# A change to a kernel

A Trainium2 kernel in raw Bass. Each change is traced through the code before it is run; then its result is given, and at the end why.

## The inputs

From the reference program:

~~~python
kernel_name = 'mk_flamingo_gated_d1_seqx_r8_e6acc1'
~~~

The reference program's inputs, by name, type and shape:

~~~text
x: float32 [16, 56, 128]
ctx_1024: float32 [16, 1500, 128]
mask_BxS2_bf1: bool [16, 1500]
g_xattn: float32 [1]
g_ffn: float32 [1]
L0_xattn_ln1_s: float32 [128]
L0_xattn_ln1_b: float32 [128]
L0_xattn_lnc_s: float32 [128]
L0_xattn_lnc_b: float32 [128]
L0_xattn_Wq: float32 [128, 1024]
L0_xattn_Wkv: float32 [128, 2048]
L0_xattn_null_kv: float32 [2, 64]
L0_xattn_Wo: float32 [1024, 128]
L0_xattn_lno_s: float32 [128]
L0_xattn_lno_b: float32 [128]
L0_ffn_wr: float32 [128, 8]
L0_ffn_br: float32 [8]
L0_ffn_w1: float32 [8, 128, 512]
L0_ffn_b1: float32 [8, 512]
L0_ffn_w2: float32 [8, 512, 128]
L0_ffn_b2: float32 [8, 128]
~~~

## The kernel

This version passes the check below. Parts that the changes do not touch are left out, as marked.

~~~python
import concourse.bass as bass
from concourse import mybir
from contextlib import ExitStack
def gated_cross_attention_moe_kernel(nc, x, ctx, mask, cols, rows, Wq, Wkv, Wo, wr, w1, b1, w2, b2,
                                     ident_f32, ident_f16, out):
    fp32, fp16 = mybir.dt.float32, mybir.dt.float16
    ALU = mybir.AluOpType
    ACT = mybir.ActivationFunctionType
    AX = mybir.AxisListType.X
    B, NQ, D = x.shape
    NKEY = ctx.shape[1]
    INNER = Wq.shape[1]
    H = 16
    DH = INNER // H
    NP = H // 2
    E, _, F = w1.shape
    FC = F // 128
    NC = 12
    CK = NKEY // NC
    R = H * NQ
    HR = R // 2
    RT = R // 128
    KB = NKEY // 3
    NMX = 3 * RT
    TT = 2 * NQ
    NT = B // 2
    NTOK = B * NQ
    GT = NT // 2
    NG = 2
    GTOK = GT * TT
    HC = NC // 2
    PB = 4
    ATT_SCALE = float(H) ** -0.5
    W_SCALE = 64.0
    SHIFT = 10 * 0.6931471805599453
    MASKED = 60000.0
    MASK_BIAS = 1.0e37
    TP = CK + 1
# ... lines 39 to 41 left out
    r_dram = nc.dram_tensor("r_scratch", (2, R), fp32, kind="Internal").ap()
    es = ExitStack()
    with es:
        def sb(name, shape, dt=fp32):
            return es.enter_context(nc.sbuf_tensor(name, shape, dt))
        def sem(name):
            return es.enter_context(nc.semaphore(name))
# ... lines 49 to 54 left out
        qh = sb("qh", [D, 2, R], fp16)
        ql = sb("ql", [D, 2, R], fp16)
        PP = sb("PP", [128, 2, PB, R], fp16)
# ... lines 58 to 68 left out
        M = sb("M", [D, H, D])
# ... lines 70 to 88 left out
        T = sb("T", [D, D])
# ... lines 90 to 96 left out
        nvrep = sb("nvrep", [128, TT])
        NVb = sb("NVb", [TT, D])
        early = sb("early", [128, 3 * INNER])
        Wq_s = early[:, 0:INNER]
        Wkv_s = early[:, INNER:3 * INNER]
        NH = 2 * FC * GTOK
        gh = early[:, 0:NH // 2].bitcast(fp16).rearrange("p (a f n) -> p a f n", a=2, f=FC)
        gl = [v[:, :, :].rearrange("p h d -> p (h d)")[:, 0:NH // 2].rearrange("p (f n) -> p f n", f=FC)
              for v in (Gh, Gl)]
        Wo_s = sb("Wo_s", [128, NP, D])
# ... lines 107 to 120 left out
        wr_s = sb("wr_s", [D, E])
        b1_s = sb("b1_s", [E * FC, 128])
        b1T = sb("b1T", [128, E * FC])
        b2_s = sb("b2_s", [E, D])
        sc = sb("sc", [TT, NT, E])
# ... lines 126 to 137 left out
        S = es.enter_context(nc.psum_tensor("S", [128, 4, 512], fp32))
        A = es.enter_context(nc.psum_tensor("A", [128, 2, 512], fp32))
        X = es.enter_context(nc.psum_tensor("X", [128, 2, 512], fp32))
        Xh = X[:, :, :].bitcast(fp16)
        XT = [Xh[:, i, 0:HC * TP].rearrange("p (c k) -> p c k", k=TP) for i in range(2)]
# ... lines 143 to 173 left out
        m_ready = sem("m_ready")
        m_copied = sem("m_copied")
        c0_var = sem("c0_var")
        c0_rs = sem("c0_rs")
        z0_done = sem("z0_done")
        nv_ready = sem("nv_ready")
        x1_done = sem("x1_done")
        x8_stats = sem("x8_stats")
# ... lines 182 to 196 left out
        qlo_done = sem("qlo_done")
        null_done = sem("null_done")
# ... lines 199 to 204 left out
        mt_ready = sem("mt_ready")
        slot_done = sem("slot_done")
# ... lines 207 to 217 left out
        tanh_done = sem("tanh_done")
        b1_ready = sem("b1_ready")
        b1_copied = sem("b1_copied")
        sc_ready = sem("sc_ready")
        sc_copied = sem("sc_copied")
# ... lines 223 to 237 left out
            def __init__(self, s, wait_ge):
                self.sem, self.wait_ge, self.base, self.n = s, wait_ge, 0, 0
            def wait(self):
                self.wait_ge(self.sem, self.base + self.n)
            def link(self, ins):
                ins.then_inc(self.sem, 1)
                self.n += 1
                self.wait()
        def waiter(eng, gate):
            def wait_ge(s, value):
                eng.wait_ge(s, value)
                if not isinstance(value, int):
                    eng.sem_inc(gate, 1)
            return wait_ge
        def ahead(b, c):
            return (b, c + 2) if c + 2 < NC else (b + 1, c + 2 - NC)
        Y_PE, Y_DVE, X1_DVE, XT_PE, XT_ACT = 7, 11, 20, 22, 26
        EXPERTS_SPLIT = {0: (0, 1), 1: (2, 3), B - 2: (4, 5), B - 1: (6, 7)}
        EXPERTS_LOADED = {0: (2, 3), 1: (4, 5), B - 2: (6, 7)}
        def flags(b):
            return dict(main=b >= 0, prep=b + 1 < B, znext=b + 2 < B, load=b + 3 < B,
                        tail=b >= 1, b_ge2=b >= 2, y=b >= 2 and b % 2 == 0, t0y=b >= 3 and b % 2 == 1,
                        prev=b >= 0, wexp=EXPERTS_SPLIT.get(b, ()), wload=EXPERTS_LOADED.get(b, ()),
                        group=b == B - 1)
        STEADY = [flags(4), flags(5)]
        for f_ in STEADY:
            f_["load"] = True
        def iterate(eng, body, last):
            for b in (-1, 0, 1):
                body(b, b % 2, flags(b))
            with eng.Fori(2, last - 1, 2) as i:
                body(i, 0, STEADY[0])
                body(i + 1, 1, STEADY[1])
            for b in range(last, B):
                body(b, b % 2, flags(b))
# ... lines 273 to 287 left out
            def load_expert(e):
                if e >= 2:
                    sp.wait_ge(wsplit, e - 1)
                sp.dma_start(wst[:, e % 2, 0, :], w1[e]).then_inc(ld_we[e % 2], 16)
                sp.dma_start(wst[:, e % 2, 1, :].rearrange("p (f d) -> p f d", d=D),
                             w2[e].rearrange("(f p) d -> p f d", p=128)).then_inc(ld_we[e % 2], 16)
# ... lines 294 to 296 left out
            def move_null(n):
                wait_ge(null_done, 2 * n + 2)
                sp.dma_start(null7[:, :], nullrow[0:1, :].rearrange("o (r t) -> o r t", t=RT)).then_inc(null_in, 16)
            def body(b, p, f):
                if f["load"]:
                    wait_ge(zc_done, b + 2)
                    wait_ge(stats_done, b + 2)
                    sp.dma_start(raw[:, 1 - p], ctx_v[b + 3]).then_inc(ld_ctx[1 - p], 16)
                if f["tail"]:
                    wait_ge(a_copied, b)
                    if f["b_ge2"]:
                        wait_ge(r_done, b - 1)
                    sp.dma_start(S7[:, :], Af[0:1, :].rearrange("o (r t) -> o r t", t=RT)).then_inc(s7_in, 16)
                if f["tail"]:
                    wait_ge(r_done, b)
                    sp.dma_start(r_dram[0, :].rearrange("(r t) -> r t", t=RT), R7[:, :]).then_inc(r_out, 16)
                    wait_ge(r_out, 16 * b)
                    if f["b_ge2"]:
                        wait_ge(an_done, b - 1)
                    sp.dma_start(Rb[:, :], r_dram[0:1, :].partition_broadcast(128)).then_inc(rb_in, 16)
                if f["znext"]:
                    wait_ge(t7_done, b + 2)
                    move_null(b + 2)
                for e in f["wload"]:
                    load_expert(e)
# ... lines 322 to 337 left out
        def _(pool):
            wait_ge = waiter(pool, pool_gate)
            ch = Chain(pool_step, wait_ge)
            def ln_small(s, m, r, t1, t2, eps, done=None, gain=1.0):
                n = m.shape[1]
                ch.link(pool.tensor_tensor(t1, s[:, :, 1], s[:, :, 4], ALU.add))
                ch.link(pool.tensor_scalar(m, t1, 0.5, 0.0, ALU.mult, ALU.add))
                ch.link(pool.tensor_tensor(t1, s[:, :, 1], s[:, :, 4], ALU.subtract))
                ch.link(pool.tensor_tensor(t2, t1, t1, ALU.mult))
                ch.link(pool.tensor_scalar(t1, t2, D / 4.0, float(D) * eps, ALU.mult, ALU.add))
                ch.link(pool.tensor_tensor(t2, s[:, :, 2], s[:, :, 5], ALU.add))
                ch.link(pool.tensor_tensor(t2, t1, t2, ALU.add))
                ch.link(pool.tensor_scalar(t1, t2, gain / D, 0.0, ALU.mult, ALU.add))
                ins = pool.tensor_tensor(r, t1, mhalf[0:m.shape[0], 0:n], ALU.pow)
                ins.then_inc(done, 1) if done else ch.link(ins)
            def wide(v):
                return v.unsqueeze(2).broadcast_to([CK, NC, D])
            def znorm():
                ln_small(st[:, :, :], mu[:, :], rs[:, :], tmp1[:, :], tmp2[:, :], 1e-6)
            def centre(p):
                ins = pool.tensor_tensor(zf[:, :, :], raw[:, p], wide(mu[:, :]), ALU.subtract)
                ins.then_inc(zc_done, 1)
                return ins
            def scale():
                ch.link(pool.tensor_tensor(zf[:, :, :], zf[:, :, :], wide(rs[:, :]), ALU.mult))
            def split(n, p, c0, done, hi_done=None):
                cols = mcol[:, n, c0:c0 + HC] if isinstance(n, int) else \
                    mcol[:, :, :].rearrange("p b c -> p (b c)")[:, bass.ds(n * NC + c0, HC)]
                ch.link(pool.tensor_copy(zh[:, p, c0:c0 + HC, 0], cols))
                hi, lo, z = zh[:, p, c0:c0 + HC, 1:D], zl[:, p, c0:c0 + HC, 1:D], zf[:, c0:c0 + HC, 1:D]
                ins = pool.tensor_scalar(hi, z, 1.0, 0.0, ALU.mult, ALU.add)
                if hi_done:
                    ins.then_inc(hi_done, 1)
                    wait_ge(hi_done, n + 1)
                else:
                    ch.link(ins)
                pool.tensor_tensor(lo, z, hi, ALU.subtract).then_inc(done, 1)
            def split_expert(e):
                w = wst[:, e % 2]
                pool.wait_ge(ld_we[e % 2], 32 * (e // 2 + 1))
                ch.link(pool.tensor_scalar(w, w, W_SCALE, 0.0, ALU.mult, ALU.add))
                ch.link(pool.tensor_scalar(wh[:, e], w, 1.0, 0.0, ALU.mult, ALU.add))
                pool.tensor_tensor(wl[:, e], w, wh[:, e], ALU.subtract).then_inc(wsplit, 1)
# ... lines 381 to 389 left out
            def ln_tiles(i, eps, n, gain=1.0):
                pool.wait_ge(x8_stats, i + 1)
                ln_small(st8[:, 0:n, :], mu8[:, 0:n], rs8[:, 0:n], t81[:, 0:n], t82[:, 0:n], eps, x8_small, gain)
# ... lines 393 to 396 left out
            def halves(i, cs):
                pool.wait_ge(xt_copied, i + 1)
                ch.link(pool.tensor_scalar(xTh[:, cs], xT[:, cs], 1.0, 0.0, ALU.mult, ALU.add))
                pool.tensor_tensor(xTl[:, cs], xT[:, cs], xTh[:, cs], ALU.subtract).then_inc(xhl_done, 1)
# ... lines 401 to 406 left out
            def body(b, p, f):
                if f["prep"] and f["main"]:
                    if f["tail"]:
                        wait_ge(pv_done, NC * b)
                        wait_ge(e_done, NC * b)
                    split(b + 1, 1 - p, HC, split2_done, split2h_done)
                    rows = mbias[:, b + 1, :] if isinstance(b, int) else \
                        mbias[:, :, :].rearrange("p b c -> p (b c)")[:, bass.ds((b + 1) * NC, NC)]
                    pool.tensor_copy(mb[:, 1 - p, :], rows).then_inc(mb_done, 1)
                if f["znext"]:
                    wait_ge(stats_done, b + 3)
                    znorm()
                    wait_ge(split2_done, b + 2)
                    centre(p)
                    wait_ge(zc_done, b + 3)
                    scale()
                    if f["main"]:
                        wait_ge(pv_done, NC * b + HC)
                    split(b + 2, p, 0, split1_done)
                if f["group"]:
                    ln_tiles(1, 1e-6, GT)
                    ln_tiles(2, 1e-5, GT)
                if f["tail"]:
                    wait_ge(rb_in, 16 * b)
                    if f["b_ge2"] and p == 1:
                        wait_ge(y_ready, b - 1)
                    pool.tensor_tensor(An[:, :, 1 - p, :], Af[:, :].rearrange("d (h n) -> d h n", n=NQ),
                                       Rb[:, :].rearrange("d (h n) -> d h n", n=NQ), ALU.mult).then_inc(an_done, 1)
                for e in f["wexp"]:
                    split_expert(e)
            LN_STEPS = 9
            PER = 1 + LN_STEPS + 1 + 2
            for b in (-1, 0, 1):
                body(b, b % 2, flags(b))
            n0 = ch.n
            with pool.Fori(2, B - 3, 2) as i:
                ch.base, ch.n = PER * i - 2 * PER + n0, 0
                body(i, 0, STEADY[0])
                assert ch.n == PER
                body(i + 1, 1, STEADY[1])
                assert ch.n == 2 * PER
            ch.base, ch.n = 0, n0 + (B - 4) * PER
            for b in (B - 2, B - 1):
                body(b, b % 2, flags(b))
            b = B
            wait_ge(rb_in, 16 * b)
            pool.tensor_tensor(An[:, :, 1, :], Af[:, :].rearrange("d (h n) -> d h n", n=NQ),
                               Rb[:, :].rearrange("d (h n) -> d h n", n=NQ), ALU.mult).then_inc(an_done, 1)
            ln_tiles(3, 1e-6, GT)
            pool.wait_ge(x8_small, 4)
            ts = slice(GT, NT)
            y, x1, xn1 = y_s[:, ts, :], x_s[:, ts, :], xn[:, ts, :]
            def tiles(v):
                return v.unsqueeze(2).broadcast_to([TT, GT, D])
            def features(v):
                return v.unsqueeze(1).broadcast_to([TT, GT, D])
            pool.wait_ge(tanh_done, 1)
            ch.link(pool.tensor_tensor(y, y, tiles(mu8[:, 0:GT]), ALU.subtract))
            ch.link(pool.tensor_tensor(y, y, tiles(rs8[:, 0:GT]), ALU.mult))
            ch.link(pool.tensor_tensor(y, y, features(lno_s), ALU.mult))
            ch.link(pool.tensor_tensor(y, y, features(lno_b), ALU.add))
            ch.link(pool.tensor_tensor(y, y, tiles(gates[:, 0:1].broadcast_to([TT, GT])), ALU.mult))
            pool.tensor_tensor(x1, x1, y, ALU.add).then_inc(x1_done, 1)
            ln_tiles(4, 1e-5, GT)
            pool.wait_ge(x8_small, 5)
            ch.link(pool.tensor_tensor(xn1, x1, tiles(mu8[:, 0:GT]), ALU.subtract))
            pool.tensor_tensor(xn1, xn1, tiles(rs8[:, 0:GT]), ALU.mult).then_inc(xt_in, 1)
            halves(3, slice(GTOK, NTOK))
        @block.scalar
        def _(act):
            act.dma_start(cols_s[:, :], cols).then_inc(ld_cols, 16)
            act.dma_start(idf[:, :], ident_f32).then_inc(ld_idf, 16)
            act.dma_start(idh[:, :], ident_f16).then_inc(ld_idh, 16)
            for s in range(6):
                dst = (WqT, WkT, WvT)[s // 2]
                act.wait_ge(wt_ready, s + 1)
                act.activation(dst[:, 4 * (s % 2):4 * (s % 2) + 4, :].rearrange("p t d -> p (t d)"),
                               X[:, s % 2, :], ACT.Copy, scale=ATT_SCALE * W_SCALE if s < 2 else 1.0).then_inc(wt_copied, 1)
            def xt_copy(i, scale, bias):
                act.wait_ge(xt_ready, i + 1)
                act.activation(xT[:, (i % 2) * GTOK:(i % 2 + 1) * GTOK], (A[:, i] if i < 2 else X[:, 1])[:, 0:GTOK],
                               ACT.Identity, scale=scale, bias=bias).then_inc(xt_copied, 1)
            act.wait_ge(ld_cols, 16)
            xt_copy(0, ln1_s, ln1_b)
            xt_copy(1, ln1_s, ln1_b)
            for s in range(4):
                h0 = 8 * (s // 2) + s % 2
                act.wait_ge(g_ready, s + 1)
                act.activation(Gh[:, h0:h0 + 7:2, :], S[:, s, :].rearrange("p (t d) -> p t d", d=D),
                               ACT.Copy).then_inc(ghi_done, 1)
            def exps(b, c, p, between=None):
                k = c % PB
                s = S[0:CK, 2 * (c % 2):2 * (c % 2) + 2, 0:HR]
                act.wait_ge(sim_done, NC * b + c + 1)
                if not (isinstance(b, int) and NC * b + c < PB):
                    act.wait_ge(pv_done, NC * b + c + 1 - PB)
                if c == 0:
                    act.wait_ge(mb_done, b + 1)
                act.activation(s, s, ACT.Exp, bias=mb[:, p, c:c + 1]).then_inc(e_done, 1)
                if between:
                    between()
                act.wait_ge(e_done, NC * b + c + 1)
                act.activation(Ph[:, k, :].rearrange("p (a r) -> p a r", a=2), s, ACT.Copy).then_inc(hi_done, 1)
            def value_copy(k):
                h0 = 8 * (k // 2) + k % 2
                act.wait_ge(m_ready, k + 1)
                act.activation(M[:, h0:h0 + 7:2, :], A[:, k % 2, :].rearrange("p (t d) -> p t d", d=D),
                               ACT.Copy).then_inc(m_copied, 1)
            def zt_copy(nb, p, j):
                dst, done = ((zTh, zth_copied), (zTl, ztl_copied))[j % 2]
                c0 = HC * CK * (j // 2)
                act.wait_ge(zt_ready, 4 * nb + j + 1)
                act.activation(dst[:, p, c0:c0 + HC * CK].rearrange("p (c k) -> p c k", k=CK),
                               XT[j % 2][:, :, 0:CK], ACT.Copy).then_inc(done, 1)
            def queries(n, p, j):
                query_hi(n, p, j, X[:, j, 0:HR])
                if j == 0:
                    act.wait_ge(null_in, 16 * n)
                null_scores(j, X[0:1, j, 0:HR])
            def query_hi(n, p, j, bank):
                act.wait_ge(q_ready, 2 * n + j + 1)
                act.activation(qh[:, p, j * HR:(j + 1) * HR], bank, ACT.Identity,
                               scale=rowmask[:, 0:1], bias=rowbias[:, 0:1]).then_inc(qhi_done, 1)
            def null_scores(j, row):
                act.activation(nullrow[0:1, j * HR:(j + 1) * HR], row, ACT.Copy, scale=-1.0 / W_SCALE).then_inc(null_done, 1)
            def body(b, p, f):
                nb, np_ = b + 1, 1 - p
                def between(c):
                    return c >= 10 and f["znext"] and f["main"] and (f["y"] or c == 11)
                for c in range(NC):
                    if (f["main"] and c + 2 < NC) or (f["prep"] and c + 2 >= NC):
                        exps(*ahead(b, c), p if c + 2 < NC else np_,
                             (lambda: shifts(nb, np_)) if c == 9 and f["main"] and f["prep"] else
                             (lambda j=c - 10: queries(b + 2, p, j)) if between(c) else None)
                    if c >= 10 and f["znext"] and not between(c):
                        queries(b + 2, p, c - 10)
                    if f["group"] and c == 9:
                        xt_copy(2, 1.0, 0.0)
                    if c == 9 and f["prep"] and not f["main"]:
                        shifts(nb, np_)
            def shifts(nb, np_):
                act.wait_ge(mt_ready, nb + 1)
                act.activation(qh[0:1, np_, :].rearrange("o (r t) -> o r t", t=RT),
                               X[0:1, :, :].rearrange("o a r -> o (a r)")[:, 0:R]
                               .rearrange("o (t r) -> o r t", t=RT), ACT.Copy).then_inc(slot_done, 1)
                act.wait_ge(t7_done, nb + 1)
                act.activation(P07[:, np_, :], t7[:, :], ACT.Exp).then_inc(p0_done, 1)
            value_copy(0)
            for j in range(4):
                zt_copy(0, 0, j)
            for j in range(2):
                query_hi(0, 0, j, S[:, 2 + j, 0:HR])
            for j in range(2):
                null_scores(j, S[0:1, 2 + j, 0:HR])
            for k in range(1, 4):
                value_copy(k)
            act.wait_ge(ld_f, 16 * 4)
            act.activation(gates, gates, ACT.Tanh).then_inc(tanh_done, 1)
            body(-1, 1, flags(-1))
            act.wait_ge(nv_ready, 1)
            act.activation(NVb[:, :], A[0:TT, 0, 0:D], ACT.Copy).then_inc(m_copied, 1)
            act.wait_ge(b1_ready, 1)
            act.activation(b1T[:, :], A[:, 1, 0:E * FC], ACT.Copy).then_inc(b1_copied, 1)
            for b in (0, 1):
                body(b, b % 2, flags(b))
            with act.Fori(2, B - 3, 2) as i:
                body(i, 0, STEADY[0])
                body(i + 1, 1, STEADY[1])
            body(B - 2, 0, flags(B - 2))
            body(B - 1, 1, flags(B - 1))
            def hidden(g):
                n, f = divmod(g, FC)
                s = S[:, g % 4, 0:GTOK]
                act.wait_ge(h_ready, g + 1)
                act.activation(s, s, ACT.Gelu, scale=1.0 / W_SCALE,
                               bias=b1T[:, FC * (n % E) + f:FC * (n % E) + f + 1]).then_inc(gf_done, 1)
                act.wait_ge(gf_done, g + 1)
                if n >= 2:
                    act.wait_ge(ye_ready, GT * (n - 1))
                act.activation(gh[:, n % 2, f, :], s, ACT.Copy).then_inc(gh_done, 1)
            def one_hot_copy(g):
                act.wait_ge(ohT_ready, g + 1)
                act.activation(onehT[:, g * GT:(g + 1) * GT, :].rearrange("e t n -> e (t n)"), X[0:E, 1, 0:GTOK],
                               ACT.Copy).then_inc(ohT_copied, 1)
            def bias2_copy(g):
                act.wait_ge(b2_ready, g + 1)
                if g:
                    act.wait_ge(moe_fin, g)
                act.activation(b2s[:, :, :].rearrange("p t d -> p (t d)"), X[0:TT, 1, :], ACT.Copy).then_inc(b2_copied, 1)
            for g in range(NG * E * FC):
                if g == 5:
                    one_hot_copy(0)
                if g == 7:
                    bias2_copy(0)
                if g == XT_ACT:
                    xt_copy(3, 1.0, 0.0)
                if g == 39:
                    one_hot_copy(1)
                if g == 46:
                    bias2_copy(1)
                hidden(g)
        @block.vector
        def _(dve):
            ch = Chain(dve_step, dve.wait_ge)
            def stats(dst, src, n, done):
                for c in range(n):
                    ins = dve.bn_stats(dst[:, c, :], src[:, c, :])
                ins.then_inc(done, 1)
            def wide8(v, n=NT):
                return v.unsqueeze(2).broadcast_to([TT, n, D])
            def wide12(v):
                return v.unsqueeze(2).broadcast_to([CK, NC, D])
            def apply_norm(i, dst, src, n, done):
                dve.wait_ge(x8_small, i + 1)
                ch.link(dve.tensor_tensor(dst, src, wide8(mu8[:, 0:n], n), ALU.subtract))
                ins = dve.tensor_tensor(dst, dst, wide8(rs8[:, 0:n], n), ALU.mult)
                ch.link(ins) if done is None else ins.then_inc(done, 1)
            def build_t():
                dve.wait_ge(const_ready, 1)
                dve.wait_ge(ld_cols, 16)
                dve.wait_ge(ld_idf, 16)
                ch.link(dve.tensor_scalar(T[:, :], idf[:, :], lnc_s, None, ALU.mult))
                ch.link(dve.tensor_scalar(T[0:1, :], T[0:1, :], 0.0, lnc_s[0:1, :], ALU.mult, ALU.subtract))
                ch.link(dve.tensor_copy(T[:, 0:1], lnc_b))
                dve.tensor_copy(nvrep[:, :], nv_c.broadcast_to([128, TT])).then_inc(t_ready, 1)
            def mask_columns():
                dve.wait_ge(ld_m, 16)
                ch.link(dve.tensor_copy(maskf[:, :, :], mask_s[:, :, :]))
                ch.link(dve.tensor_scalar(mbias[:, :, :], maskf[:, :, :], 1.0, MASK_BIAS, ALU.subtract, ALU.mult))
                dve.tensor_scalar(mcol[:, :, :], maskf[:, :, :], 1.0 - MASKED, MASKED, ALU.mult,
                                  ALU.add).then_inc(mask_ready, 1)
            def g_low(s):
                h0 = 8 * (s // 2) + s % 2
                dve.wait_ge(ghi_done, s + 1)
                dve.tensor_tensor(Gl[:, h0:h0 + 7:2, :], S[:, s, :].rearrange("p (t d) -> p t d", d=D),
                                  Gh[:, h0:h0 + 7:2, :], ALU.subtract).then_inc(glo_done, 1)
            def halves_hi(i):
                cs = slice((i % 2) * GTOK, (i % 2 + 1) * GTOK)
                dve.wait_ge(xt_copied, i + 1)
                ch.link(dve.tensor_copy(xTh[:, cs], xT[:, cs]))
            def halves_lo(i):
                cs = slice((i % 2) * GTOK, (i % 2 + 1) * GTOK)
                dve.tensor_tensor(xTl[:, cs], xT[:, cs], xTh[:, cs], ALU.subtract).then_inc(xhl_done, 1)
            dve.wait_ge(ld_x, 16)
            stats(st8, x_s, NT, x8_stats)
            build_t()
            dve.wait_ge(ld_ctx[0], 16)
            stats(st, raw[:, 0], NC, stats_done)
            dve.wait_ge(stats_done, 1)
            ch.link(dve.tensor_tensor(tmp1[:, :], st[:, :, 1], st[:, :, 4], ALU.subtract))
            ch.link(dve.tensor_tensor(tmp2[:, :], tmp1[:, :], tmp1[:, :], ALU.mult))
            ch.link(dve.tensor_scalar(tmp1[:, :], tmp2[:, :], D / 4.0, D * 1e-6, ALU.mult, ALU.add))
            ch.link(dve.tensor_tensor(tmp2[:, :], st[:, :, 2], st[:, :, 5], ALU.add))
            ch.link(dve.tensor_tensor(tmp2[:, :], tmp1[:, :], tmp2[:, :], ALU.add))
            dve.tensor_scalar(tmp1[:, :], tmp2[:, :], 1.0 / D, None, ALU.mult).then_inc(c0_var, 1)
            ch.link(dve.tensor_tensor(mu[:, :], st[:, :, 1], st[:, :, 4], ALU.add))
            ch.link(dve.tensor_scalar(mu[:, :], mu[:, :], 0.5, None, ALU.mult))
            apply_norm(0, xn[:, :, :], x_s[:, :, :], NT, xt_in)
            dve.wait_ge(wt_copied, 4)
            dve.tensor_scalar(WkT[:, :, 0], WkT[:, :, 0], -1.0, nk_c, ALU.mult, ALU.add).then_inc(fold_k, 1)
            dve.tensor_tensor(zf[:, :, :], raw[:, 0], wide12(mu[:, :]), ALU.subtract).then_inc(zc_done, 1)
            mask_columns()
            dve.wait_ge(wt_copied, 6)
            dve.tensor_scalar(WvT[:, :, 0], WvT[:, :, 0], nv_c, None, ALU.subtract).then_inc(fold_v, 1)
            dve.wait_ge(zc_done, 1)
            dve.wait_ge(c0_rs, 1)
            dve.tensor_tensor(zf[:, :, :], zf[:, :, :], wide12(rs[:, :]), ALU.mult).then_inc(z0_done, 1)
            dve.wait_ge(z0_done, 1)
            dve.wait_ge(mask_ready, 1)
            ch.link(dve.tensor_copy(zh[:, 0, 0:HC, 0], mcol[:, 0, 0:HC]))
            ch.link(dve.tensor_copy(zh[:, 0, 0:HC, 1:D], zf[:, 0:HC, 1:D]))
            dve.tensor_tensor(zl[:, 0, 0:HC, 1:D], zf[:, 0:HC, 1:D], zh[:, 0, 0:HC, 1:D],
                              ALU.subtract).then_inc(split1_done, 1)
# ... lines 680 to 688 left out
                if step == 0:
                    dve.wait_ge(x8_small, 2 * g + 2)
                    ch.link(dve.tensor_tensor(y, y, wide8(mu8[:, 0:GT], GT), ALU.subtract))
                if step == 1:
                    ch.link(dve.tensor_tensor(y, y, wide8(rs8[:, 0:GT], GT), ALU.mult))
                if step == 2:
                    ch.link(dve.tensor_tensor(y, y, lno_s.unsqueeze(1).broadcast_to([TT, GT, D]), ALU.mult))
                if step == 3:
                    ch.link(dve.tensor_tensor(y, y, lno_b.unsqueeze(1).broadcast_to([TT, GT, D]), ALU.add))
                if step == 4:
                    dve.wait_ge(tanh_done, 1)
                    ch.link(dve.scalar_tensor_tensor(x_s[:, ts, :], y, gates[:, 0:1], x_s[:, ts, :], ALU.mult, ALU.add))
                if step == 5:
                    stats(st8, x_s[:, ts, :], GT, x8_stats)
            def tokens(g, step):
                ts = slice(g * GT, (g + 1) * GT)
                if step == 0:
                    dve.wait_ge(x8_small, 2 * g + 3)
                    ch.link(dve.tensor_tensor(xn[:, ts, :], x_s[:, ts, :], wide8(mu8[:, 0:GT], GT), ALU.subtract))
                else:
                    dve.tensor_tensor(xn[:, ts, :], xn[:, ts, :], wide8(rs8[:, 0:GT], GT), ALU.mult).then_inc(xt_in, 1)
            def route(g, step):
                ts = slice(g * GT, (g + 1) * GT)
                scg, eq, oh = sc[:, ts, :], eqm[:, ts, :], oneh[:, ts, :]
                erow_w = erow[:, :].unsqueeze(1).broadcast_to([TT, GT, E])
                if step == 0:
                    dve.wait_ge(sc_ready, g + 1)
                    dve.tensor_tensor(scg, X[0:TT, 1, 0:GT * E].rearrange("p (t e) -> p t e", e=E),
                                      br_r.unsqueeze(1).broadcast_to([TT, GT, E]), ALU.add).then_inc(sc_copied, 1)
                    dve.wait_ge(sc_copied, g + 1)
                    ch.link(dve.reduce_max(scm[:, ts], scg, AX))
                    ch.link(dve.tensor_tensor(eq, scg, scm[:, ts].unsqueeze(2).broadcast_to([TT, GT, E]), ALU.is_equal))
                else:
                    ch.link(dve.tensor_tensor(eq, eq, erow_w, ALU.mult))
                    ch.link(dve.tensor_reduce(esel[:, ts], eq, AX, ALU.min))
                    ch.link(dve.tensor_tensor(oh, erow_w, esel[:, ts].unsqueeze(2).broadcast_to([TT, GT, E]), ALU.is_equal))
                    dve.tensor_scalar(onehs[:, ts, :], oh, 1.0 / W_SCALE, None, ALU.mult).then_inc(oneh_done, 1)
            def sub(b, c):
                k = c % PB
                dve.wait_ge(hi_done, NC * b + c + 1)
                dve.tensor_tensor(Pl[:, k, :].rearrange("p (a r) -> p a r", a=2),
                                  S[0:CK, 2 * (c % 2):2 * (c % 2) + 2, 0:HR],
                                  Ph[:, k, :].rearrange("p (a r) -> p a r", a=2), ALU.subtract).then_inc(lo_done, 1)
            def reciprocals(b):
                dve.wait_ge(s7_in, 16 * (b + 1))
                dve.wait_ge(p0_done, b + 1)
                pb = b_par[0]
                ch.link(dve.tensor_tensor(tot7[:, :], S7[:, :], P07[:, pb, :], ALU.add))
                dve.reciprocal(R7[:, :], tot7[:, :]).then_inc(r_done, 1)
            b_par = [0]
            def take_y(b, bank):
                dve.wait_ge(y_ready, b)
                dst = y_s[:, :, :].rearrange("p t d -> p (t d)")
                lo_ = (b - 2) * (D // 2)
                v = dst[:, lo_:lo_ + D] if isinstance(b, int) else dst[:, bass.ds(lo_, D)]
                dve.tensor_tensor(v, X[0:TT, bank, 0:D], NVb[:, :], ALU.add).then_inc(y_done, 2)
            def queries(n, p, j, banks=X):
                dve.wait_ge(null_done, 2 * n + j + 1)
                dve.scalar_tensor_tensor(ql[:, p, j * HR:(j + 1) * HR], banks[:, j, 0:HR], rowmask[:, 0:1],
                                         qh[:, p, j * HR:(j + 1) * HR], ALU.mult,
                                         ALU.subtract).then_inc(qlo_done, 1)
            def zt_copy(nb, p, j):
                dst, done = ((zTh, zth_copied), (zTl, ztl_copied))[j % 2]
                c0 = HC * CK * (j // 2)
                dve.wait_ge(zt_ready, 4 * nb + j + 1)
                dve.tensor_copy(dst[:, p, c0:c0 + HC * CK].rearrange("p (c k) -> p c k", k=CK),
                                XT[j % 2][:, :, 0:CK]).then_inc(done, 1)
            def a_copy(b, b_ge1):
                dve.wait_ge(pv_done, NC * b + NC)
                if b_ge1:
                    dve.wait_ge(an_done, b)
                dve.tensor_copy(Af[:, :].rearrange("d (a r) -> d a r", a=2), A[:, :, 0:HR]).then_inc(a_copied, 1)
            def context_stats(n, p, ks, ld_value):
                if ks[0] == 0:
                    dve.wait_ge(zc_done, n)
                    dve.wait_ge(ld_ctx[p], ld_value)
                for k in ks:
                    ins = dve.bn_stats(st[:, k, :], raw[:, p, k, :])
                if ks[-1] == NC - 1:
                    ins.then_inc(stats_done, 1)
            def reduce(nb, j):
                blk, t = divmod(j, RT)
                dve.wait_ge(mx_ready, NMX * nb + j + 1)
                dve.reduce_max(mx3[:, t, blk:blk + 1], X[:, j % 2, 0:KB], AX).then_inc(mx_red, 1)
            def body(b, p, f):
                nb, np_ = b + 1, 1 - p
                for c in range(NC):
                    j0 = 3 * (c - 2)
                    maxima = f["prep"] and 2 <= c <= 8
                    if maxima and c == 3:
                        dve.wait_ge(null_in, 16 * (nb + 1))
                        dve.tensor_scalar(null7s[:, :], null7[:, :], SHIFT - 1.0, None, ALU.add).then_inc(ns_done, 1)
                    if maxima:
                        reduce(nb, j0)
                        reduce(nb, j0 + 1)
                    if maxima and c == 8:
                        reduce(nb, j0 + 2)
                    if c == 9 and f["prep"]:
                        dve.wait_ge(mx_red, NMX * (nb + 1))
                        dve.wait_ge(ns_done, nb + 1)
                        ch.link(dve.tensor_reduce(negm[:, :], mx3[:, :, :], AX, ALU.max, negate=True))
                        dve.scalar_tensor_tensor(mneg[:, :], negm[:, :], SHIFT - 2.0, null7s[:, :], ALU.add,
                                                 ALU.min).then_inc(mneg_done, 1)
                        dve.wait_ge(mneg_done, nb + 1)
                        if f["prev"]:
                            dve.wait_ge(p0_done, nb)
                        dve.scalar_tensor_tensor(t7[:, :], mneg[:, :], 1.0, null7[:, :], ALU.add,
                                                 ALU.subtract).then_inc(t7_done, 1)
                    if c == NC - 1 and f["main"] and f["prep"]:
                        a_copy(b, f["tail"])
                    late = c == 10 and not f["y"]
                    if c >= 10 and f["znext"] and not late:
                        queries(b + 2, p, c - 10)
                    if c == 9 and f["load"]:
                        context_stats(b + 3, 1 - p, range(HC), 16 * ((b - p) // 2 + 2 + p) if isinstance(b, int)
                                      else (b - p) * 8 + 32 + 16 * p)
                    zts = f["main"] and f["prep"]
                    if c == 0 and zts:
                        zt_copy(nb, np_, 0)
                        zt_copy(nb, np_, 1)
                    if c == 1 and zts:
                        zt_copy(nb, np_, 2)
                    if (f["main"] and c + 2 < NC) or (f["prep"] and c + 2 >= NC):
                        sub(*ahead(b, c))
                    if f["znext"] and late:
                        queries(b + 2, p, c - 10)
                    if maxima and c < 8:
                        reduce(nb, j0 + 2)
                    if c == 1 and zts:
                        zt_copy(nb, np_, 3)
                    if c < 2 and zts:
                        if f["znext"]:
                            context_stats(b + 2, p, range(HC + 3 * c, HC + 3 * c + 3), None)
                    if f["group"]:
                        if c == 0:
                            dve.wait_ge(y_done, NT)
                            stats(st8, y_s[:, 0:GT, :], GT, x8_stats)
                        if 2 <= c <= 4:
                            residual(0, 2 * (c - 2))
                            residual(0, 2 * (c - 2) + 1)
                        if c == 7:
                            tokens(0, 0)
                            tokens(0, 1)
                        if c == 9:
                            halves_hi(2)
                            halves_lo(2)
                        if c == 11:
                            route(0, 0)
                            route(0, 1)
                    if c == 5 and f["tail"]:
                        b_par[0] = 1 - p
                        reciprocals(b - 1)
                    if c == NC - 1 and f["y"]:
                        take_y(b, 0)
            queries(0, 0, 0, S[:, 2:4, :])
            queries(0, 0, 1, S[:, 2:4, :])
            for b in (-1, 0, 1):
                body(b, b % 2, flags(b))
            n0, PER = ch.n, 1 + 1
            with dve.Fori(2, B - 5, 2) as i:
                ch.base, ch.n = PER * i - 2 * PER + n0, 0
                body(i, 0, STEADY[0])
                assert ch.n == PER
                body(i + 1, 1, STEADY[1])
                assert ch.n == 2 * PER
            ch.base, ch.n = 0, n0 + (B - 6) * PER
            for b in range(B - 4, B):
                body(b, b % 2, flags(b))
            YB = [A[0:TT, 0, 0:D], A[0:TT, 1, 0:D], X[0:TT, 0, 0:D]]
            def gather(n, t):
                k, e = GT * n + t, n % E
                tile = (n // E) * GT + t
                dve.wait_ge(ye_ready, k + 1)
                if e == 0:
                    dve.tensor_scalar(moe[:, tile, :], YB[k % 3], onehs[:, tile, e:e + 1], None,
                                      ALU.mult).then_inc(ye_done, 1)
                else:
                    dve.wait_ge(ye_done, k - GT + 1)
                    dve.scalar_tensor_tensor(moe[:, tile, :], YB[k % 3], onehs[:, tile, e:e + 1], moe[:, tile, :],
                                             ALU.mult, ALU.add).then_inc(ye_done, 1)
            def low(g):
                n, f = divmod(g, FC)
                dve.wait_ge(gh_done, g + 1)
                dve.tensor_tensor(gl[n % 2][:, f, :], S[:, g % 4, 0:GTOK], gh[:, n % 2, f, :],
                                  ALU.subtract).then_inc(gl_done, 1)
            def finish(g):
                ts = slice(g * GT, (g + 1) * GT)
                dve.wait_ge(ye_done, GT * E * (g + 1))
                dve.wait_ge(b2_copied, g + 1)
                dve.tensor_tensor(moe[:, ts, :], moe[:, ts, :], b2s[:, :, :], ALU.add).then_inc(moe_fin, 1)
                dve.wait_ge(moe_fin, g + 1)
                dve.scalar_tensor_tensor(xn[:, ts, :], moe[:, ts, :], gates[:, 1:2], x_s[:, ts, :], ALU.mult,
                                         ALU.add).then_inc(fin_done, 1)
            for g in range(NG * E * FC):
                if g == 2:
                    a_copy(B - 1, True)
                low(g)
                if g >= FC:
                    gather((g - FC) // GT, g % GT)
                if g == 4:
                    b_par[0] = 1
                    reciprocals(B - 1)
                if g == Y_DVE:
                    take_y(B, 1)
                    dve.wait_ge(y_done, B)
                    stats(st8, y_s[:, GT:NT, :], GT, x8_stats)
                if g == X1_DVE:
                    dve.wait_ge(x1_done, 1)
                    stats(st8, x_s[:, GT:NT, :], GT, x8_stats)
                if g in (32, 33):
                    route(1, g - 32)
                if g == 37:
                    finish(0)
            for t in range(GT):
                gather(NG * E - 1, t)
            finish(1)
        @block.tensor
        def _(pe):
            mm = pe.matmul
            pe.wait_ge(ld_idf, 16)
            pe.wait_ge(ld_wq, 16)
            for s in range(6):
                if s >= 2:
                    pe.wait_ge(wt_copied, s - 1)
                if s == 2:
                    pe.wait_ge(t_ready, 1)
                    pe.wait_ge(ld_wk, 16)
                if s == 4:
                    pe.wait_ge(ld_wv, 16)
                for i in range(4):
                    t = 4 * (s % 2) + i
                    o = X[:, s % 2, i * D:(i + 1) * D]
                    if s < 2:
                        ins = pe.transpose(o, Wq_s[:, t * 128:(t + 1) * 128], idf[:, :])
                    else:
                        w0 = (s // 2 - 1) * INNER + t * 128
                        ins = mm(o, Wkv_s[:, w0:w0 + 128], T[:, :], start=True, stop=True)
                ins.then_inc(wt_ready, 1)
            def head_product(s, i, lhs, rhs, bank):
                h = 8 * (s // 2) + s % 2 + 2 * i
                r0 = DH * (h % 2)
                return mm(bank[:, i * D:(i + 1) * D], lhs[r0:r0 + DH, h // 2, :], rhs[r0:r0 + DH, h // 2, :],
                          start=True, stop=True)
            def transpose_tokens(i, t0, bank):
                pe.wait_ge(xt_in, i + 1)
                for t in range(GT):
                    ins = pe.transpose(bank[:, t * TT:(t + 1) * TT], xn[:, t0 + t, :], idf[0:TT, 0:TT])
                ins.then_inc(xt_ready, 1)
            transpose_tokens(0, 0, A[:, 0])
            transpose_tokens(0, GT, A[:, 1])
            for s in range(4):
                if s == 0:
                    pe.wait_ge(fold_k, 1)
                for i in range(4):
                    ins = head_product(s, i, WqT, WkT, S[:, s, :])
                ins.then_inc(g_ready, 1)
            def value_step(k):
                if k < 16:
                    s, i = divmod(k, 4)
                    if i == 0:
                        pe.wait_ge(*((xt_copied, s + 1) if s < 2 else (m_copied, s - 1)))
                    ins = head_product(s, i, WvT, Wo_s, A[:, s % 2, :])
                    if i == 3:
                        ins.then_inc(m_ready, 1)
                elif k < 16 + NP:
                    t = k - 16
                    if t == 0:
                        pe.wait_ge(m_copied, 3)
                    ins = mm(A[0:TT, 0, 0:D], nvrep[:, :], Wo_s[:, t, :], start=(t == 0), stop=(t == NP - 1))
                    if t == NP - 1:
                        ins.then_inc(nv_ready, 1)
                else:
                    pe.wait_ge(ld_f, 16 * 4)
                    pe.wait_ge(m_copied, 4)
                    pe.transpose(A[:, 1, 0:E * FC], b1_s[:, :], idf[0:E * FC, 0:E * FC]).then_inc(b1_ready, 1)
            def sim(b, c, p):
                if c == 0:
# ... lines 966 to 968 left out
                    pe.wait_ge(ztl_copied, 2 * b + 2)
                if not (isinstance(b, int) and NC * b + c < 2):
                    pe.wait_ge(lo_done, NC * b + c - 1)
                ks = slice(c * CK, (c + 1) * CK)
# ... lines 973 to 977 left out
            def pv(b, c, p, b_ge1, half):
                if c == 0 and half == 0:
                    if b_ge1:
                        pe.wait_ge(a_copied, b)
                    else:
                        pe.wait_ge(m_copied, 5)
                        pe.wait_ge(b1_copied, 1)
                k, n = c % PB, 0
                if half == 0:
# ... lines 987 to 996 left out
            def zt(nb, p, j):
                z = (zh, zl)[j % 2]
                for i in range(HC):
                    ins = pe.transpose(XT[j % 2][:, i, 0:CK], z[:, p, HC * (j // 2) + i, :], idh[0:CK, 0:CK])
                ins.then_inc(zt_ready, 1)
            def queries(n, p, j, n_ge1, banks=X):
                if n_ge1 and j == 0:
                    pe.wait_ge(slot_done, n)
                xh, xl = (v[:, n * NQ:(n + 1) * NQ] if isinstance(n, int) else v[:, bass.ds(n * NQ, NQ)]
                          for v in (xTh, xTl))
                for i in range(H // 2):
                    h = j * (H // 2) + i
                    o = banks[:, j, i * NQ:(i + 1) * NQ]
                    mm(o, Gh[:, h, :], xh, start=True, stop=False)
                    mm(o, Gh[:, h, :], xl, start=False, stop=False)
                    ins = mm(o, Gl[:, h, :], xh, start=False, stop=True)
                ins.then_inc(q_ready, 1)
            def aux(b, p, c, part, f):
                nb, np_ = b + 1, 1 - p
                if c == 0 and part < 2 and f["main"]:
                    pe.wait_ge(qlo_done, 2 * nb + 1 + part)
                    if part == 0:
# ... lines 1019 to 1021 left out
                    zt(nb, np_, part)
                if c == 1 and part < 2 and f["main"]:
                    pe.wait_ge((split2h_done, split2_done)[part], nb + 1)
                    pe.wait_ge((zth_copied, ztl_copied)[part], 2 * nb + 1)
                    zt(nb, np_, 2 + part)
                if 2 <= c <= 8:
                    j = 3 * (c - 2) + part
                    blk, t = divmod(j, RT)
                    if j < 2:
                        pe.wait_ge((zth_copied, ztl_copied)[j], 2 * nb + 2)
                        if not f["main"]:
                            pe.wait_ge(qhi_done, 2)
                    else:
                        pe.wait_ge(mx_red, NMX * nb + j - 1)
                    mm(X[:, j % 2, 0:KB], qh[:, np_, t:R:RT], zTh[:, np_, blk * KB:(blk + 1) * KB],
                       start=True, stop=True).then_inc(mx_ready, 1)
                    if not f["main"] and j % 2:
                        value_step(4 + j // 2)
                if c == 9 and not f["main"] and part == 1:
                    value_step(14)
                    value_step(15)
                if c == 9 and part == 2:
# ... lines 1044 to 1047 left out
                    ins.then_inc(mt_ready, 1)
                    if not f["main"]:
                        for k in range(16, 17 + NP):
                            value_step(k)
                if c == 10 and part >= 1 and f["znext"]:
                    queries(b + 2, p, part - 1, True)
            def project(b, bank):
                pe.wait_ge(an_done, b)
                for h in range(H):
                    ins = mm(X[0:TT, bank, 0:D], An[:, h, :, :].rearrange("d u n -> d (u n)"), M[:, h, :],
                             start=(h == 0), stop=(h == H - 1))
                ins.then_inc(y_ready, 2)
            def body(b, p, f):
                for c in range(NC):
                    scores = f["main"] if c + 2 < NC else f["prep"]
                    if c == 10 and f["main"]:
                        pv(b, c, p, f["tail"], 0)
                        pv(b, c, p, f["tail"], 1)
                    if f["group"] and c == NC - 1:
                        route(0)
                        up(0)
                        up(1)
                    if scores:
                        sim(*ahead(b, c), p if c + 2 < NC else 1 - p)
                    for part in range(3):
                        if f["prep"]:
                            aux(b, p, c, part, f)
                        if f["main"] and c != 10 and part < 2:
                            pv(b, c, p, f["tail"], part)
                    if f["group"]:
                        if c == 9:
                            transpose_tokens(1, 0, X[:, 1])
                        if c == NC - 1:
                            up(2)
                            up(3)
                    if c == NC - 1 and f["y"]:
                        if f["znext"]:
                            pe.wait_ge(qlo_done, 2 * b + 5)
                        else:
                            pe.wait_ge(slot_done, b + 2)
                        project(b, 0)
            def route(g):
                pe.wait_ge(xt_copied, g + 3)
                for t in range(GT):
                    tile = g * GT + t
                    ins = mm(X[0:TT, 1, t * E:(t + 1) * E], xT[:, tile * TT:(tile + 1) * TT], wr_s[:, :], start=True, stop=True)
                ins.then_inc(sc_ready, 1)
            def one_hot(g):
                pe.wait_ge(oneh_done, g + 1)
                for t in range(GT):
                    ins = pe.transpose(X[0:E, 1, t * TT:(t + 1) * TT], oneh[:, g * GT + t, :], idf[0:TT, 0:TT])
                ins.then_inc(ohT_ready, 1)
            def bias2(g):
                pe.wait_ge(ohT_copied, g + 1)
                for t in range(GT):
                    ins = mm(X[0:TT, 1, t * D:(t + 1) * D], onehT[:, g * GT + t, :], b2_s[:, :], start=True, stop=True)
                ins.then_inc(b2_ready, 1)
            def up(g):
                n, f = divmod(g, FC)
                e = n % E
                if g < 4:
# ... lines 1109 to 1119 left out
            YB = [A[0:TT, 0, 0:D], A[0:TT, 1, 0:D], X[0:TT, 0, 0:D]]
            def down(n, t):
# ... lines 1122 to 1126 left out
                i = 0
                for f in range(FC):
                    if t == 0:
                        pe.wait_ge(gl_done, FC * n + f + 1)
                    for gg, w in ((gh[:, p], wh), (gh[:, p], wl), (gl[p], wh)):
                        ins = mm(YB[k % 3], gg[:, f, t * TT:(t + 1) * TT], w[:, e, 1, f * D:(f + 1) * D],
                                 start=(i == 0), stop=(i == 3 * FC - 1))
                        i += 1
                ins.then_inc(ye_ready, 1)
# ... lines 1136 to 1150 left out
            pe.wait_ge(glo_done, 4)
            queries(0, 0, 0, False, S[:, 2:4, :])
            queries(0, 0, 1, False, S[:, 2:4, :])
            iterate(pe, body, B - 2)
            LEAD = FC + 1
# ... lines 1156 to 1158 left out
            for k in range(NG * E * GT):
                if k + LEAD < NG * E * FC:
                    up(k + LEAD)
                down(k // GT, k % GT)
# ... lines 1163 to 1176 left out
_INS = ['Wq', 'Wkv', 'Wo', 'wr', 'w1', 'b1', 'w2', 'b2']
def kernel(**inputs):
# ... lines 1179 to 1184 left out
    def give(name, a):
        arrays[name] = a
        args.append(nc.dram_tensor(name, a.shape, _mybir.dt.from_np(a.dtype), kind="ExternalInput").ap())
# ... lines 1188 to 1191 left out
    give("cols_dram", _np.stack([inputs["L0_xattn_lnc_s"], inputs["L0_xattn_lnc_b"], inputs["L0_xattn_ln1_s"],
                                 inputs["L0_xattn_ln1_b"], _np.tile(nk, 2), _np.tile(nv, 2)], axis=1))
# ... lines 1194 to 1200 left out
    args.append(nc.dram_tensor("out_dram", (16, 56, 128), _mybir.dt.float32, kind="ExternalOutput").ap())
# ... lines 1202 to 1205 left out
~~~

## The check

Each version is built for the chip and then run in the instruction-level simulator with its race detector on. The run must end, and the outputs must be finite and agree with the reference within bounds. A version can fail by a data race, a semaphore race, a deadlock, NaN or inf, wrong values, a read of memory that it has not written, or a refusal by the build. The simulator fills memory that was never written with NaN and refuses most reads of bytes that still belong to an earlier tile. The race detector takes semaphore waits and drains, with what follows from them, as order. Queue order serves between TensorE's matmuls and transposes, except in the row-tile case below; on another engine it does not order a compute instruction's write after an earlier compute instruction's read, whatever the distance. It also counts as data races, when nothing orders them, two engines on one PSUM bank and 32-partition quadrant, reads included; two matmuls from different row tiles of one tiling mode into one bank and quadrant; and two Pool instructions in which different Q7 cores both read or both write the same 16 partitions, the cores being counted from each operand's start partition. A wait on an engine's compute instruction covers its earlier compute instructions. Most reads of SBUF or PSUM bytes last written under another tensor's name are refused, padding included.

## Change 1, to the kernel above

~~~diff
--- before.py
+++ after.py
@@ -538,6 +538,11 @@
                         exps(*ahead(b, c), p if c + 2 < NC else np_,
                              (lambda: shifts(nb, np_)) if c == 9 and f["main"] and f["prep"] else
                              (lambda j=c - 10: queries(b + 2, p, j)) if between(c) else None)
+                    if c == 10 and not f["main"]:
+                        act.wait_ge(nv_ready, 1)
+                        act.activation(NVb[:, :], A[0:TT, 0, 0:D], ACT.Copy).then_inc(m_copied, 1)
+                        act.wait_ge(b1_ready, 1)
+                        act.activation(b1T[:, :], A[:, 1, 0:E * FC], ACT.Copy).then_inc(b1_copied, 1)
                     if c >= 10 and f["znext"] and not between(c):
                         queries(b + 2, p, c - 10)
                     if f["group"] and c == 9:
@@ -563,10 +568,6 @@
             act.wait_ge(ld_f, 16 * 4)
             act.activation(gates, gates, ACT.Tanh).then_inc(tanh_done, 1)
             body(-1, 1, flags(-1))
-            act.wait_ge(nv_ready, 1)
-            act.activation(NVb[:, :], A[0:TT, 0, 0:D], ACT.Copy).then_inc(m_copied, 1)
-            act.wait_ge(b1_ready, 1)
-            act.activation(b1T[:, :], A[:, 1, 0:E * FC], ACT.Copy).then_inc(b1_copied, 1)
             for b in (0, 1):
                 body(b, b % 2, flags(b))
             with act.Fori(2, B - 3, 2) as i:
@@ -796,6 +797,8 @@
                                                  ALU.subtract).then_inc(t7_done, 1)
                     if c == NC - 1 and f["main"] and f["prep"]:
                         a_copy(b, f["tail"])
+                    if c in (3, 5) and not f["main"]:
+                        queries(0, 0, (c - 3) // 2, S[:, 2:4, :])
                     late = c == 10 and not f["y"]
                     if c >= 10 and f["znext"] and not late:
                         queries(b + 2, p, c - 10)
@@ -840,8 +843,6 @@
                         reciprocals(b - 1)
                     if c == NC - 1 and f["y"]:
                         take_y(b, 0)
-            queries(0, 0, 0, S[:, 2:4, :])
-            queries(0, 0, 1, S[:, 2:4, :])
             for b in (-1, 0, 1):
                 body(b, b % 2, flags(b))
             n0, PER = ch.n, 1 + 1
~~~

### Trace

**Step 1, the hunks in order.**
- Hunk 1 (scalar, `body`): a block guarded by `c == 10 and not f["main"]` reads `A` bank 0 into `NVb` and `A` bank 1 into `b1T`. It waits `nv_ready`, `b1_ready` and increments `m_copied`, `b1_copied`.
- Hunk 2 (scalar): the same four lines leave the place after `body(-1, 1, flags(-1))`.
- Hunk 3 (vector, `body`): for `c in (3, 5) and not f["main"]`, `queries(0, 0, 0 or 1, S[:, 2:4, :])`. It reads `S` banks 2 and 3 and `qh[:, 0]`, writes `ql[:, 0]`, waits `null_done`, increments `qlo_done`.
- Hunk 4 (vector): the same two calls leave the place before the first `body`.

**Step 2, sizes and guards.** The output is (16, 56, 128), which gives B = 16, NQ = 56, R = 896, HR = 448, RT = 7, NMX = 21, TT = 112. `main=b >= 0` is false only for b = -1, and both STEADY sets come from flags(4) and flags(5). So each new block runs once per engine. In hunk 3, (3-3)//2 = 0 and (5-3)//2 = 1, so both halves are made once and in the old order. No `ch.link` is added, so `n0` and PER stay as they were.

**Step 3, scalar: can the new waits be met at c = 10?** Before them the engine issues `exps(0, 0, 0)`, which waits `sim_done` 1, then `e_done` 1. The tensor engine issues the `nv_ready` and `b1_ready` work at c = 9, part 2: `for k in range(16, 17 + NP): value_step(k)`, with k = 16..24. k = 16 waits `m_copied` 3 and k = 24 waits `m_copied` 4 and `ld_f` 64. The four `value_copy` calls sit ahead of `body(-1)` and give 4. Thus nothing in these steps needs an instruction placed after the new block, and `sim(0, 0)` comes later on the same tensor queue. No cycle here.

**Step 4, who depends on the moved copies?** `pv(0, 0)` waits `m_copied` 5 and `b1_copied` 1, in body(0). The fifth increment now comes earlier in the scalar stream, still after the four of `value_copy`. No wait expects 5 from elsewhere, so the count keeps a single meaning.

**Step 5, does anything delayed behind the new block stall the tensor engine?** After it, scalar does `queries(1, 1, 0)`, waiting `q_ready` 3 and `null_in` 16. The tensor engine produces q_ready 3 at c = 10, part 1, after `slot_done` 1 from `shifts`, at scalar c = 9. It does not wait on `m_copied` 5 until body(0). Vector at c = 10 waits `hi_done` 1 in `sub(0, 0)`, then `null_done` 3; scalar reaches both. The order holds together.

**Step 6, `A` banks.** The copies read `A[0:TT, 0, 0:D]` and `A[:, 1, 0:E * FC]`. Could another engine be in bank 0 or 1 meanwhile? The b1 transpose into bank 1 is issued before `sim(0, 0)`, and scalar has waited `sim_done` 1 before the copies, so it is complete by then. In `body(-1)` after c = 9 the tensor engine's printed targets are S and X; sim's own lines are partly left out. The next `A` writer is `pv(0, 0)`, gated by Step 4's waits. Vector touches `A` first in `a_copy(0)`, after `pv_done` 12. Bank sharing closes with `pe.wait_ge(m_copied, 5)` and `pe.wait_ge(b1_copied, 1)`.

**Step 7, `NVb` and `b1T` readers.** `take_y` first reads NVb at b = 2, after `y_ready`, which descends from `pv`. `hidden` reads b1T on scalar far later; the tensor engine waited for `b1_copied` 1, and `h_ready` follows. Writing earlier removes no order from either.

**Step 8, vector: can the delayed queries block a producer?** At c = 2 vector now starts with `reduce(0, 0)`, waiting `mx_ready` 1. The tensor engine's first max product waits `zth_copied` 2 and `qhi_done` 2, both from scalar's preamble, not from `qlo_done`. The `aux` wait on `qlo_done` needs `f["main"]`. Value steps inside need `m_copied`, again scalar. At c = 3, `null_in` 16 comes from SP once `null_done` is 2, and scalar makes that in its preamble; SP's call is in left-out lines. Then `null_done` 1 at c = 3 and 2 at c = 5 are already met. After c = 5 the flow continues to `reduce` 11 unhindered.

**Step 9, S banks 2 and 3.** Do later writes still follow the reads? `sim(0, 1)` writes banks 2 and 3 at c = 11, and its `lo_done` wait is skipped because NC*b + c = 1 < 2. Lines 966 to 968 are not shown. The printed path is enough: for j = 20 the tensor engine issues `pe.wait_ge(mx_red, NMX * nb + j - 1)`, that is 19. The nineteenth reduction is j = 18, at c = 8. Vector issued both queries by c = 5, and a wait on an instruction covers its earlier ones. Scalar's readers of these banks, `query_hi` and `null_scores`, precede `null_done` 2, which vector waited for at c = 5, so they are covered in turn. `exps(0, 0)` uses banks 0 and 1.

**Step 10, `ql` before its readers.** The max products read only qh and zTh. The first consumer is `sim(0, 0)` at c = 10, behind the same wait for 19, so ql[:, 0] is written before it even without the unseen lines. A later `queries(2, 0, ...)` rewrite of ql half 0 is untouched.

**Step 11, `qh` row 0.** `shifts(0, 0)` writes `qh[0:1, 0, :]`, which the moved queries read across all partitions. This could now race, since the reads moved nearer. Scalar waits `mt_ready` 1; the tensor product carrying it comes at c = 9, part 2, and the tensor queue has already waited for mx_red 19. Both reads at c = 3 and c = 5 are before that reduction. The write is therefore after them. Their data are ready too: `null_scores(j)` follows both `query_hi` on scalar, so `null_done` covers the qh writes.

**Step 12, bank conflicts during c = 3 to 5.** Vector reads S banks 2 and 3 while the tensor engine writes X and A banks, and scalar is in `value_copy` on A. No shared bank. The operands keep the old shape, with one PSUM tensor input and an SBUF output, so the build has nothing new to refuse.

**Step 13, semaphore `qlo_done`.** Increments 1 and 2 occur at c = 3 and 5, and 3 and 4 at c = 10 and 11 on the same engine. Waits of body(0) for 1 and 2 keep their meaning.

**Step 14, weighing.** No fault was found. The riskiest new access is the late read of S banks 2 and 3 and of qh row 0, closed by the `mx_red` wait of 19. The forecast is a run that ends with the right values; the residual doubt is in the left-out lines of sim, aux and the preambles.

Verdict before the run: it passes the check (chance of passing: 92 in 100).

### Result

The version passed the check.

## Why change 1 passed

A near version failed with a data race:

~~~text
RaceCondition: Single-core race (core 0)
WRITE(qh) without proper synchronization with prior op READ(qh) which is DVE instruction #86, but this WRITE is only synchronized with DVE instructions through #84.
Prior Instruction I-1853 : DVE TensorScalarPtr wait:S[null_done]>=1 out=[dt.float16@ql_set:[[1792, 128], [1, 448]]] in=[dt.float32@S_set+1024:[[2048, 128], [1, 448]], dt.float32@rowmask_set:[[1, 128], [1, 1]], dt.float16@qh_set:[[1792, 128], [1, 448]]] op0=AluOpType.mult reverse0=False op1=AluOpType.subtract reverse1=False apply_transpose=False is_tensor_scalar_addr=False is_scalar_tensor_tensor=True is_tensor_tensor_scan=False negate_second_output=False  update:S[qlo_done]++1
[cut]
~~~

From that version to this one:

~~~diff
--- before.py
+++ after.py
@@ -798,7 +798,6 @@
                     if c == NC - 1 and f["main"] and f["prep"]:
                         a_copy(b, f["tail"])
-                    if c == 9 and not f["main"]:
-                        queries(0, 0, 0, S[:, 2:4, :])
-                        queries(0, 0, 1, S[:, 2:4, :])
+                    if c in (3, 5) and not f["main"]:
+                        queries(0, 0, (c - 3) // 2, S[:, 2:4, :])
                     late = c == 10 and not f["y"]
                     if c >= 10 and f["znext"] and not late:
~~~

The easiest place to break is row 0 of `qh[:, 0]`. Vector's moved `queries` reads it, and scalar's `shifts` later overwrites it through `qh[0:1, np_, :]` after `mt_ready` 1. The tensor queue reaches the product behind `mt_ready` only after `pe.wait_ge(mx_red, NMX * nb + j - 1)`, which is 19 at j = 20. The nineteenth reduction is j = 18 at c = 8. Vector issues both query instructions before it, at c = 3 and c = 5, so the wait covers them.

The near version placed both calls at c = 9, after the instruction that increments `t7_done`. Its message names the read as DVE #86, with `null_done` >= 1, so it is the j = 0 query, and says the write is synchronized only through #84. By the printed order #84 is likely the instruction that increments `mneg_done`, with the `t7` instruction between. The message does not name it or the writing instruction, which is likely the one in `shifts`.

The deciding rule is in the check's text: a wait on an engine's compute instruction covers its earlier compute instructions, not later ones. In the kernel before the change, both calls stood before `body(-1)`, ahead of every reduction, under the same wait. The reads of `S` banks 2 and 3 are covered by it too, before `sim(0, 1)` writes them.

On a chip. No chip run of this version is shown, and a pass in the simulator leaves that open.

The trace in hindsight. The forecast was right, and by the right cause. Steps 9 and 11 decided it: the wait for 19 and both reads before j = 18. Step 13 is false where it says "Waits of body(0) for 1 and 2 keep their meaning": with nb = 1, `pe.wait_ge(qlo_done, 2 * nb + 1 + part)` gives 3 and 4. Increments 3 and 4 still come after 1 and 2 on the same engine, so the verdict stands. Steps 6 and 9 touched left-out lines of `sim`, and Step 8 left-out lines of SP; the pass settles, for the simulator, that they hide no fault.

To carry over. When a compute instruction's read is moved later on its engine, find which of that engine's compute instructions the overwriting instruction has waited for, directly or through another engine, and check that the read is issued no later than that one.
